# Graph neighbour aggregation followed by a ternary-weight gated feed-forward layer

A Trainium2 kernel in raw Bass, and a series of changes to it. Each change is traced through the code, then its result is given.

The first phase walks 80 slots: PE multiplies the layer-normed node tiles by the two GNN weights and sums 157 edge chunks, in 32 blocks over three PSUM banks, into the adjacency matrix a_t, while ACT, DVE and Pool evacuate banks, build one-hot operands and make the weights ternary. The second phase runs 33 feed-forward units, each split into pieces "G0" to "G3", "U0" to "U3" and, three iterations later, "D0" to "D3"; "O" pieces return the result to node rows. PE writes piece i into bank RING[i % 7], and ACT or DVE, as by_act says, takes it out, with a scale from nscale except for "O"; some ACT pieces go to d_one and Pool adds them to their accumulator or, for "O", to x_sb. Order between engines comes from semaphores: piece_ready counts PE's pieces, act_took and dve_took count the takes of each engine in the order of pieces through the table took, and d_added counts Pool's adds.

## The inputs

The reference program's inputs, by name, type and shape:

~~~text
x: float32 [1250, 512]
src: int32 [20000]
dst: int32 [20000]
L0_gnn_W_self: float32 [512, 512]
L0_gnn_W_neigh: float32 [512, 512]
L0_gnn_b: float32 [512]
L0_ffn_w_gate: float32 [1408, 512]
L0_ffn_w_up: float32 [1408, 512]
L0_ffn_w_down: float32 [512, 1408]
~~~

## The kernel

This version passes the check below. Parts that the changes do not touch are left out, as marked.

~~~python
from contextlib import ExitStack
import concourse.bass as bass
from concourse import mybir
F32 = mybir.dt.float32
F32R = mybir.dt.float32r
BF16 = mybir.dt.bfloat16
U16 = mybir.dt.uint16
I32 = mybir.dt.int32
ALU = mybir.AluOpType
ACT = mybir.ActivationFunctionType
P = 128
WIN = 50
ROUND = 12582912.0
LN_EPS = 1e-5
NORM_EPS = 1e-12
Q_EPS = 1e-5
SLOPE = 0.01
def gnn_ffn(nc, x, src, dst, w_self, w_neigh, bias, w_gate, w_up, w_down, out):
    N, D = x.shape
    E = src.shape[0]
    F = w_gate.shape[0]
    TP = 125
    NT = N // TP
    KD = D // P
    NF = F // P
    NC = -(-E // P)
    NCP = 160
    EPD = E // N
    SC = 5
    NB = 1 + NC // SC
    LASTB = N - WIN
    WINS = [(0, 14), (4, 22), (11, 31), (18, 40), (24, 50)]
    WINS_0 = [(0, 14), (4, 30)]
    WINS_N = [(8, 31), (17, 38), (26, 45), (35, 50), (45, 50)]
    HOTW = NT * max(b - a for a, b in WINS)
    assert (N, D, E, F) == (TP * NT, 512, EPD * N, 1408) and NC == 157 == 2 + SC * (NB - 1) and NT * WIN <= 512
    HOT = 7
    RW = 4 * P
    RAWS = 4
    DEG = [(0, 3), (3, 6), (6, NT)]
    DEG_SLOT = [36, 57]
    DEG_BLOCKS = [11, 20]
    CHECK, FLAG = 20, 27
    DEG_COL = 500
    TQ = 126
    CT = [(0, 3), (3, 6), (6, NT)]
    CW = 512
# ... lines 48 to 58 left out
    def place(name, shape, dt, region, offset=0):
        return nc.alloc_sbuf_tensor_at(name, shape, dt, offset=at[region] + offset)
    def small(name, shape, dt):
        width = {F32: 4, F32R: 4, I32: 4, BF16: 2, U16: 2}[dt]
        for n in shape[1:]:
            width *= n
        o = used["small"]
        used["small"] = o + -(-width // 32) * 32
        assert used["small"] <= 13184, 0
        return place(name, shape, dt, "small", o)
# ... lines 69 to 77 left out
    SB, SBS = 8, 3
    hot_src = place("hot_src", [P, SBS, SB, P], BF16, "tq_d")
    MAGS = 2
# ... lines 81 to 152 left out
    with ExitStack() as ctx:
        bank = [ctx.enter_context(nc.psum_tensor(f"bank{i}", [P, 512], F32)) for i in range(8)]
        def bf(i):
            return bank[i][:, :].bitcast(BF16)
        def sem(name):
            return ctx.enter_context(nc.semaphore(name))
        const_done = sem("const_done")
        edges_in = sem("edges_in")
        LN_GROUPS = [(0, 1), (1, 2), (2, 4), (4, NT)]
# ... lines 162 to 172 left out
        rstd = sem("rstd")
        normed = sem("normed")
        xn_T = sem("xn_T")
        xnT_done = sem("xnT_done")
        y_ready = sem("y_ready")
        z_ready = sem("z_ready")
        yhi_done = sem("yhi_done")
        ylo_done = sem("ylo_done")
        z_out = sem("z_out")
        z_done = sem("z_done")
        src_wide = sem("src_wide")
        hot_made = sem("hot_made")
        hot_used = sem("hot_used")
        zeroed = sem("zeroed")
        rows_set = sem("rows_set")
        checked = sem("checked")
        joined = sem("joined")
        block_done = sem("block_done")
        block_out = sem("block_out")
# ... lines 192 to 195 left out
        SLOTS = 8 * NT
        FIRST = 6
        def chunks_in(slot):
            def upto(s):
                return 0 if s < FIRST else min(NC, -(-NC * (s - FIRST + 1) // (SLOTS - FIRST)))
            return range(upto(slot - 1), upto(slot))
        first_chunk = [0] + [2 + SC * (k - 1) for k in range(1, NB)]
        last_chunk = [c - 1 for c in first_chunk[1:]] + [NC - 1]
        def window(c):
            k = max(k for k in range(NB) if first_chunk[k] <= c)
            return k, *(WINS_0 if k == 0 else WINS_N if k == NB - 1 else WINS)[c - first_chunk[k]]
        def chunk_used(c):
            k = window(c)[0]
            return (block_done, k + 1) if c == last_chunk[k] else (hot_used, c + 1 - k)
        def blocks_ending(slot):
            return [k for k in range(NB) if last_chunk[k] in chunks_in(slot)]
# ... lines 212 to 223 left out
        JOBS = len(job_load)
        load_end = [sum(n for _, n in loads[:l + 1]) for l in range(len(loads))]
        assert JOBS == 3 * NF * KD
        def tq_of(j):
            if j < 2 * NF * KD:
                return tq_gu[:, j // KD, (j % KD) * P:(j % KD + 1) * P]
            o, f = down_order[j - 2 * NF * KD]
            return tq_d[:, o, f * P:(f + 1) * P]
        def raw_of(j):
            l, i = job_load[j]
            return raw[:, l % RAWS, i * P:(i + 1) * P]
        def mag_of(j):
            l, i = job_load[j]
            return (mag_early if l < LOADS1 else mag_late)[:, l % MAGS, i * P:(i + 1) * P]
        LOADS1 = 2 * NF + 3
        JOBS1 = load_end[LOADS1 - 1]
        def jobs_in(slot, lag):
            def upto(s):
                return max(0, min(JOBS1, -(-JOBS1 * (s - lag + 1) // (SLOTS - 16))))
            return range(upto(slot - 1), upto(slot))
        GB, GC = 50, 32
        GK, GQ = N // GB, NCP // GC
# ... lines 246 to 266 left out
        def x1_bank(t):
            return bank[t % 2 if t < 7 else 7]
        xhi_done = sem("xhi_done")
        xlo_done = sem("xlo_done")
        NL = len(loads) - LOADS1
        def down_jobs(n):
            lo, hi = (LOADS1 + max(0, min(NL, 3 * i // 2)) for i in (n, n + 1))
            return range(load_end[lo - 1], load_end[hi - 1])
        UNITS = [(0, 0), (0, 1), (1, 0), (1, 1), (0, 2), (1, 2)]
        UNITS += [(f, c) for f in range(2, NF - 3) for c in range(3)] + [(f, c) for c in (2, 0, 1) for f in range(NF - 3, NF)]
        NU = len(UNITS)
        assert NU == 3 * NF and CT[2][1] * TQ <= CW + CT[2][0] * TQ
        unit = {fc: u for u, fc in enumerate(UNITS)}
        first_of = [min(unit[f, c] for c in range(3)) for f in range(NF)]
        last_of = [max(unit[f, c] for c in range(3)) for f in range(NF)]
        LAG = 3
        EARLY = 5
        TURN = ["G0", "U0", "D1", "G1", "U1", "D2", "G2", "U2", "D3", "G3", "U3", "D0"]
        def by_act(u, what):
            if what == "O":
                return u in (6, 8, 0, 1)
            return what in ("G0", "U0") or what == "U1" and u < EARLY or what in ("D1", "D3")[:2 if u < NU - 1 else 0]
        def width(u):
            a, b = CT[UNITS[u][1]]
            return (b - a) * TQ
        def before(u):
            f, c = UNITS[u]
            return unit.get((f - 1, c))
        turn_of = {}
        pieces = []
        FINAL = [unit[NF - 1, c] for c in (2, 0, 1)]
# ... lines 298 to 303 left out
            for u in FINAL:
                if n == {FINAL[0]: FINAL[0] + LAG + 1, FINAL[1]: NU + LAG - 2, FINAL[2]: NU + LAG - 1}[u]:
                    for t in range(*CT[UNITS[u][1]]):
                        pieces.append((t, "O"))
                        turn_of[t, "O"] = n
        index = {p: i for i, p in enumerate(pieces)}
        RING = [2, 6, 1, 0, 4, 3, 5]
        added = {}
        for p in pieces:
            if by_act(*p) and (p[1] in ("O", "U1") or p[1][0] == "D" and UNITS[p[0]][0]):
                added[p] = len(added) + 1
        out_of = {t: v for v in FINAL for t in range(*CT[UNITS[v][1]])}
        stage = {}
        slot_before = {}
        for p in added:
            o = {"D1": 0, "D3": 1, "U1": 0}[p[1]] if p[1] != "O" else len([q for q in stage if q[1] == "O"]) % 2
            same = [q for q in stage if stage[q][0] == o]
            stage[p] = (o, len(same) % 2)
            if len(same) >= 2:
                slot_before[p] = same[-2]
        took = {}
        for i, p in enumerate(pieces):
            took[p] = 1 + sum(by_act(*q) == by_act(*p) for q in pieces[:i])
        BANK7 = {(0, "U3"): ("X", 7), (1, "U1"): ("T", 1, 0), (1, "U3"): ("X", 8), (2, "U1"): ("T", 0, 1), (2, "U3"): ("X", 9),
                 (3, "U3"): ("T", 1, 1), (4, "U3"): ("T", 2, 0), (6, "U3"): ("T", 3, 0), (7, "U3"): ("T", 2, 1),
# ... lines 329 to 349 left out
        def sg_of(u):
            return (sg[:, u % 2, :] if u < NU - 1 else bank[7])[:, 0:width(u)]
        def hh_of(u):
            return (hh[:, u % 2, :] if u < NU - 1 else bank[7])[:, 0:width(u)]
        def took_sem(u, what):
            return act_took if by_act(u, what) else dve_took
        def bank_of(u, what):
            return bank[RING[index[u, what] % len(RING)]]
        def nodes_of(u):
            a, b = CT[UNITS[u][1]]
            return slice(a * TQ, b * TQ)
        def job_of(u, what):
            f, k = UNITS[u][0], int(what[1])
            return {"G": KD * f + k, "U": KD * (NF + f) + k, "D": 2 * KD * NF + down_order.index((k, f))}[what[0]]
        def general_dve(dve, any_outside):
            with dve.If(any_outside):
                dve.wait_ge(block_out, NB - 1)
                dve.wait_ge(block_done, NB)
                dve.sem_inc(gen_out, 1)
# ... lines 369 to 403 left out
        def degree_row(c):
            a, b = DEG[c]
            n = (b - a) * TP + (b - a) % 2
            for s in range(NT):
                last = nc.tensor.matmul(bank[7][0:2, 0:n], ones_r[0:TP, :], a_t[:, s, a * TP:a * TP + n],
                                        start=s == 0, stop=s == NT - 1)
            return last
        def degree_columns(c):
            a, b = DEG[c]
            for t in range(a, b):
                last = nc.tensor.matmul(bank[7][0:TP, DEG_COL + t:DEG_COL + t + 1], deg_row[0:1, (t - a) * TP:(t - a + 1) * TP],
                                        ones[0:1, 0:1], start=True, stop=True, skip_group_check=True)
            return last
        def general_pe(pe, any_outside):
            with pe.If(any_outside):
                pe.wait_ge(deg_row_out, 2)
                pe.sem_inc(gen_used, 1)
                with pe.Fori(0, GK) as k:
                    pe.wait_ge(gen_out, 1 + k)
                    for j in range(GC):
                        pe.wait_ge(gen_hot, k * (GQ * GC) + j + 1)
                        nc.tensor.matmul(bank[7][0:TP, 0:NT * GB], src_gen[:, 0:TP], hot_gen[:, 0:NT * GB],
                                         start=j == 0, stop=False, skip_group_check=True).then_inc(gen_used, 1)
                    with pe.Fori(1, GQ) as q:
                        for j in range(GC):
                            pe.wait_ge(gen_hot, (k * GQ + q) * GC + j + 1)
                            nc.tensor.matmul(bank[7][0:TP, 0:NT * GB], src_gen[:, 0:TP], hot_gen[:, 0:NT * GB],
                                             start=False, stop=False, skip_group_check=True).then_inc(gen_used, 1)
                pe.wait_ge(gen_out, 1 + GK)
                for c in range(2):
# ... lines 434 to 439 left out
        def _(sp):
            def load_x(g):
                a, b = LN_GROUPS[g]
                rows = x[a * TP:b * TP, :].rearrange("(t p) d -> p t d", p=TP)
                sp.dma_start(x_sb[0:112, a:b, :], rows[0:112]).then_inc(x_in[g], 16)
                sp.dma_start(x_sb[112:TP, a:b, :], rows[112:TP]).then_inc(x_in[g], 16)
            load_x(0)
            sp.dma_start(w_sb[:, :, 0:D], w_neigh.rearrange("(k p) n -> p k n", p=P)).then_inc(w_neigh_in, 16)
            sp.wait_ge(const_done, 1)
            for i, v in enumerate((src, dst)):
                sp.dma_start(e_i[:, 2 * i, :], v[0:P * P].rearrange("(c e) -> c e", e=P)).then_inc(edges_in, 16)
                n = E // P - P
                sp.dma_start(e_i[0:n, 2 * i + 1, :], v[P * P:(P + n) * P].rearrange("(c e) -> c e", e=P)).then_inc(edges_in, 16)
                sp.dma_start(e_i[n:n + 1, 2 * i + 1, 0:E - (P + n) * P],
                             v[(P + n) * P:E].rearrange("(c e) -> c e", c=1)).then_inc(edges_in, 16)
            load_x(1)
            sp.dma_start(w_sb[:, :, D:2 * D], w_self.rearrange("(k p) n -> p k n", p=P)).then_inc(w_self_in, 16)
            load_x(2)
            load_x(3)
            sp.dma_start(bias_b[:, :], bias.rearrange("(a n) -> a n", a=1).to_broadcast([P, D])).then_inc(bias_in, 16)
            for l, (w, n) in enumerate(loads):
                if l >= RAWS:
                    sp.wait_ge(ternary, load_end[l - RAWS])
                sp.dma_start(raw[:, l % RAWS, 0:n * P], w).then_inc(raw_in[l % RAWS], 16)
            for t, what in pieces:
                if what == "O":
                    if by_act(t, what):
                        sp.wait_ge(d_added, added[t, what])
                    else:
                        sp.wait_ge(dve_took, took[t, what])
                    sp.dma_start(out[t * TP:t * TP + 112, :], x_sb[0:112, t, :]).then_inc(out_done, 16)
                    if out_of[t] != NU - 1:
                        sp.dma_start(out[t * TP + 112:(t + 1) * TP, :], x_sb[112:TP, t, :]).then_inc(out_done, 16)
            sp.wait_ge(out_done, 32 * NT)
        @block.gpsimd
        def _(pool):
            nc.gpsimd.memset(e_i[:], -1).then_inc(const_done, 1)
            nc.gpsimd.memset(ident[:], 1.0).then_inc(const_done, 1)
            nc.gpsimd.memset(ident_b[:], 1.0).then_inc(const_done, 1)
            pool.wait_ge(const_done, 3)
            for m in (ident, ident_b):
                nc.gpsimd.affine_select(out=m[:], in_=m[:], compare_op=ALU.is_equal, fill=0.0, base=0,
                                        pattern=[[-1, P]], channel_multiplier=1).then_inc(const_done, 1)
            nc.gpsimd.memset(win0[:], 0.0).then_inc(const_done, 1)
            nc.gpsimd.iota(iota[:], pattern=[[1, 512]], base=0, channel_multiplier=0,
                           allow_small_or_imprecise_dtypes=True).then_inc(const_done, 1)
            nc.gpsimd.iota(blk0[:], pattern=[[GB, GK]], base=0, channel_multiplier=0,
                           allow_small_or_imprecise_dtypes=True).then_inc(const_done, 1)
            nc.gpsimd.memset(ones[:], 1.0).then_inc(const_done, 1)
            nc.gpsimd.memset(eps[:], LN_EPS).then_inc(const_done, 1)
            nc.gpsimd.memset(xn[:], 0.0).then_inc(const_done, 1)
            for j, (lo, hi) in enumerate(WINS):
                nc.gpsimd.iota(iota_w[j][:], pattern=[[WIN, NT], [1, hi - lo]], base=lo, channel_multiplier=0,
                               allow_small_or_imprecise_dtypes=True).then_inc(rows_set, 1)
            nc.gpsimd.memset(a_t[:, :, LASTB:N].bitcast(F32), 0.0).then_inc(zeroed, 1)
            nc.gpsimd.memset(base_f[:, 0:1], 0.0).then_inc(zeroed, 1)
# ... lines 496 to 506 left out
            nc.gpsimd.memset(least[:], 0.0).then_inc(rows_set, 1)
            pool.wait_ge(rows_set, SC + 2 * (len(WINS_0) + len(WINS_N) + SC) + 2)
            nc.gpsimd.memset(gap_w[:, 0:1], WINS_0[-1][1] - 1.0).then_inc(rows_set, 1)
            for c, k in enumerate(DEG_BLOCKS):
                nc.gpsimd.memset(least[:, k - 1:k], DEG[c][1] * TP + 1.0).then_inc(rows_set, 1)
            def scales_of(l):
                js = slice(load_end[l] - loads[l][1], load_end[l])
                pool.wait_ge(abs_done, load_end[l])
                nc.gpsimd.tensor_scalar(thr[:, js], absum[:, js], 0.5 / P, 0.5 * Q_EPS, ALU.mult, ALU.add).then_inc(scales, 1)
            for l in range(LOADS1):
                scales_of(l)
            pool.wait_ge(bias_in, 16)
            pool.wait_ge(joined, NB - 1)
            for t in range(NT):
                pool.wait_ge(z_out, t + 1)
                nc.gpsimd.tensor_tensor(z[:, t, :], z[:, t, :], bias_b[0:TP, :], ALU.add).then_inc(z_done, 1)
            for l in range(LOADS1, len(loads)):
                scales_of(l)
            nc.gpsimd.tensor_scalar(nscale[:], absum[:], 1.0 / P, Q_EPS, ALU.mult, ALU.add).then_inc(nscales, 1)
            def add_down(u, what):
                p = (u, what)
                o, slot = stage[p]
                pool.wait_ge(act_took, took[p])
                if (before(u), what) in added:
                    pool.wait_ge(d_added, added[before(u), what])
                to = acc[:, int(what[1]), nodes_of(u)]
                nc.gpsimd.tensor_tensor(to, to, d_one[:, o, slot, 0:width(u)], ALU.add).then_inc(d_added, 1)
            for n in range(NU + LAG):
                if 1 <= n < NU:
                    u = n - 1
                    w = width(u)
                    pool.wait_ge(silu_done, u + 1)
                    pool.wait_ge(dve_took, took[u, "U3"])
                    if u >= 2:
                        pool.wait_ge(hlo_done, u - 1)
                    nc.gpsimd.tensor_tensor(hh[:, u % 2, 0:w], sg[:, u % 2, 0:w], u_acc[:, u % 2, 0:w], ALU.mult).then_inc(h_done, 1)
                if (n - LAG, "D1") in added:
                    add_down(n - LAG, "D1")
                if (n, "U1") in added:
                    o, slot = stage[n, "U1"]
                    pool.wait_ge(act_took, took[n, "U1"])
                    to = u_acc[:, n % 2, 0:width(n)]
                    nc.gpsimd.tensor_tensor(to, to, d_one[:, o, slot, 0:width(n)], ALU.add).then_inc(d_added, 1)
                if 1 <= n < NU:
                    u = n - 1
                    w = width(u)
                    pool.wait_ge(hhi_done, u + 1)
                    if u >= h_slots:
                        pool.wait_ge(piece_ready, index[u - h_slots, "D0"] + 1)
                    nc.gpsimd.tensor_tensor(h_lo[:, u % h_slots, 0:w], hh[:, u % 2, 0:w], h_hi[:, u % h_slots, 0:w].bitcast(F32),
                                            ALU.subtract).then_inc(hlo_done, 1)
                if (n - LAG, "D3") in added:
                    add_down(n - LAG, "D3")
                for p in added:
                    if p[1] == "O" and turn_of[p] == n:
                        o, slot = stage[p]
                        pool.wait_ge(act_took, took[p])
                        nc.gpsimd.tensor_tensor(x_sb[:, p[0], :], x_sb[:, p[0], :], d_one[0:TP, o, slot, 0:D],
                                                ALU.add).then_inc(d_added, 1)
        @block.scalar
        def _(act):
            def layernorm_root(g, ready, var, sdev, done):
                a, b = g
                act.wait_ge(ready, b)
                nc.scalar.activation(sdev[0:TP, a:b], var[0:TP, a:b, 1], ACT.Sqrt, bias=eps[0:TP, :]).then_inc(done, 1)
            def spread_src(b):
                if b >= SBS:
                    act.wait_ge(*chunk_used(SB * (b - SBS + 1) - 1))
                n = min(SB, NC - SB * b)
                nc.scalar.activation(hot_src[:, b % SBS, 0:n, 0:TP],
                                     src_lo[:, SB * b:SB * b + n, None].to_broadcast([P, n, TP]), ACT.Copy).then_inc(src_wide, 1)
            def batches_in(slot):
                cs = chunks_in(slot + 3)
                return [c // SB for c in cs if c % SB == 0]
            def abs_of(j):
                l, i = job_load[j]
                act.wait_ge(raw_in[l % RAWS], 16 * (l // RAWS + 1))
                if i == 0 and l >= MAGS:
                    act.wait_ge(ternary, load_end[l - MAGS])
                if j == JOBS1:
                    act.wait_ge(rdeg_done, 1)
                nc.scalar.activation(mag_of(j), raw_of(j), ACT.Abs, accum_out=absum[:, j:j + 1]).then_inc(abs_done, 1)
            def degree_out(c):
                n = (DEG[c][1] - DEG[c][0]) * TP
                act.wait_ge(deg_rows, c + 1)
                nc.scalar.activation(deg_row[:, 0:n], bank[7][0:2, 0:n], ACT.Copy).then_inc(deg_row_out, 1)
            act.wait_ge(const_done, 11)
            for slot in range(SLOTS + 8):
# ... lines 595 to 604 left out
                if slot == 0:
                    nc.scalar.activation(nrm[:, 0:1], eps[:], ACT.Sqrt)
                    layernorm_root(LN_GROUPS[0], stats, mv, sd, root)
                    act.wait_ge(xn_T, 1)
                    nc.scalar.activation(xnT[:, 0, 0:KD * TP], bank[3][:, 0:KD * TP], ACT.Copy).then_inc(xnT_done, 1)
                    layernorm_root(LN_GROUPS[1], stats, mv, sd, root)
                if slot == 6:
                    layernorm_root(LN_GROUPS[2], stats, mv, sd, root)
                if slot == 11:
                    layernorm_root(LN_GROUPS[3], stats, mv, sd, root)
                if i == 6 and t < NT:
                    act.wait_ge(y_ready, t + 1)
                    nc.scalar.activation(y_hi[:, t, :], bank[4 + t % 2][0:TP, :], ACT.Copy).then_inc(yhi_done, 1)
                if i == 2 and 1 <= t <= NT:
                    act.wait_ge(z_ready, t)
                    nc.scalar.activation(z[:, t - 1, :], bank[6][0:TP, :], ACT.Copy).then_inc(z_out, 1)
                if i == 5 and t + 1 < NT:
                    act.wait_ge(xn_T, t + 2)
                    nc.scalar.activation(xnT[:, t + 1, 0:KD * TP], bank[3][:, 0:KD * TP], ACT.Copy).then_inc(xnT_done, 1)
                if slot < SLOTS:
                    for j in jobs_in(slot, 6):
                        abs_of(j)
                    for k in blocks_ending(slot):
                        if k == NB - 1:
                            continue
# ... lines 630 to 633 left out
                        else:
                            act.wait_ge(block_out, k)
                            to, cols = a_t[:, :, 1:N][:, :, bass.ds(bases[k], WIN - 1)], slice(1, WIN)
                        nc.scalar.activation(to, bank[k % 3][0:TP, 0:NT * WIN].rearrange("p (s d) -> p s d", d=WIN)[:, :, cols],
                                             ACT.Copy).then_inc(block_out, 1)
                    if slot - 1 in DEG_SLOT:
                        degree_out(DEG_SLOT.index(slot - 1))
            def root_of(t):
                act.wait_ge(stats1, t + 1)
                nc.scalar.activation(sd1[0:TP, t:t + 1], mv1[0:TP, t:t + 1, 1], ACT.Sqrt, bias=eps[0:TP, :]).then_inc(root1, 1)
            def normalize1(t):
                act.wait_ge(rstd1, 2 * t + 2)
                if t >= 2:
                    act.wait_ge(x1n_T, t - 1)
                nc.scalar.activation(xn[0:TP, t % 2, :], x_sb[:, t, :], ACT.Identity, bias=shift[0:TP, t:t + 1],
                                     scale=rs1[0:TP, t:t + 1]).then_inc(normed1, 1)
            def x1_high(t):
                act.wait_ge(x1n_T, t + 1)
                if t == 8:
                    act.wait_ge(ternary, JOBS)
                nc.scalar.activation(x1_hi[:, t, :, :].rearrange("p k s -> p (k s)"), x1_bank(t)[:, 0:KD * TQ],
                                     ACT.Copy).then_inc(xhi_done, 1)
            def ternary_out(f, down):
                act.wait_ge(t_ready, turn_T["T", f, down] + 1)
                if 2 <= f < NF - 1:
                    act.wait_ge(piece_ready, index[last_of[f - 2], "D0" if down else "U3"] + 1)
                if not down:
                    nc.scalar.activation(t_gu[:, t_slot[f], :, :].rearrange("p a d -> p (a d)"), bf(7)[:, 0:2 * D],
                                         ACT.Sign).then_inc(t_done, 1)
                else:
                    nc.scalar.activation(t_d[:, t_slot[f], :], bf(7)[:, 0:D], ACT.Sign).then_inc(t_done, 1)
            for n in range(NT):
# ... lines 666 to 686 left out
                for j in down_jobs(n):
                    abs_of(j)
            def take(u, what, to):
                if took[u, what] == 1:
                    act.wait_ge(nscales, 1)
                act.wait_ge(piece_ready, index[u, what] + 1)
                j = job_of(u, what)
                nc.scalar.activation(to, bank_of(u, what)[:, 0:width(u)], ACT.Copy, scale=nscale[:, j:j + 1]).then_inc(act_took, 1)
            for n in range(NU + LAG):
                if n < NU:
                    w = width(n)
                    if n >= 2:
                        act.wait_ge(silu_done, n - 1)
                    take(n, "G0", g_acc[:, n % 2, 0:w])
                    if n >= 2:
                        act.wait_ge(h_done, n - 1)
                    take(n, "U0", u_acc[:, n % 2, 0:w])
                if n == 0:
                    normalize1(NT - 2)
                    x1_high(7)
                if n == 1:
                    root_of(NT - 1)
                if n == 2:
                    normalize1(NT - 1)
                if 1 <= n <= NU:
                    u = n - 1
                    wu = width(u)
                    act.wait_ge(dve_took, took[u, "G3"])
                    nc.scalar.activation(sg_of(u), g_acc[:, u % 2, 0:wu], ACT.Silu).then_inc(silu_done, 1)
                for what in ("D1", "D2", "D3"):
                    v = n - LAG
                    if 0 <= v and by_act(v, what):
                        o = int(what[1])
                        if (v, what) not in added:
                            take(v, what, acc[:, o, nodes_of(v)])
                        else:
                            if (v, what) in slot_before:
                                act.wait_ge(d_added, added[slot_before[v, what]])
                            take(v, what, d_one[:, stage[v, what][0], stage[v, what][1], 0:width(v)])
                    if what == "D1" and n < NU and by_act(n, "U1"):
                        o, slot = stage[n, "U1"]
                        if (n, "U1") in slot_before:
                            act.wait_ge(d_added, added[slot_before[n, "U1"]])
                        take(n, "U1", d_one[:, o, slot, 0:width(n)])
                    if what == "D2" and n - 1 > 4 and (n - 1, "U3") in BANK7:
                        ternary_out(*BANK7[n - 1, "U3"][1:])
                    if what == "D2" and 1 <= n <= NU:
                        act.wait_ge(h_done, u + 1)
                        if u >= h_slots:
                            act.wait_ge(piece_ready, index[u - h_slots, "D0"] + 1)
                        nc.scalar.activation(h_hi[:, u % h_slots, 0:wu], hh_of(u), ACT.Copy).then_inc(hhi_done, 1)
                if n == 1:
                    ternary_out(1, 0)
# ... lines 740 to 745 left out
                for p in added:
                    if p[1] == "O" and turn_of[p] == n:
                        o, slot = stage[p]
                        if p in slot_before:
                            act.wait_ge(d_added, added[slot_before[p]])
                        act.wait_ge(piece_ready, index[p] + 1)
                        nc.scalar.activation(d_one[0:TP, o, slot, 0:D], bank_of(*p)[0:TP, :], ACT.Copy).then_inc(act_took, 1)
            for t in range(*CT[UNITS[NU - 1][1]]):
                act.wait_ge(dve_took, took[t, "O"])
                nc.scalar.dma_start(out[t * TP + 112:(t + 1) * TP, :], x_sb[112:TP, t, :]).then_inc(out_done, 16)
        @block.vector
        def _(dve):
            steps = [0]
            def link(ins):
                steps[0] += 1
                ins.then_inc(prep, 1)
                dve.wait_ge(prep, steps[0])
            def normalize(t):
                if t >= 2:
                    dve.wait_ge(xn_T, t - 1)
                nc.vector.tensor_scalar(xn[0:TP, t % 2, :], x_sb[:, t, :], mv[0:TP, t, 0:1], rs[0:TP, t:t + 1],
                                        ALU.subtract, ALU.mult).then_inc(normed, 1)
            def statistics(g):
                dve.wait_ge(x_in[LN_GROUPS.index(g)], 32)
                for t in range(*g):
                    nc.vector.bn_stats(bn[0:TP, t, :], x_sb[:, t, :]).then_inc(bn_done, 1)
                for t in range(*g):
                    dve.wait_ge(bn_done, t + 1)
                    nc.vector.bn_aggr(mv[0:TP, t, :], bn[0:TP, t, :]).then_inc(stats, 1)
            def reciprocals(i):
                a, b = LN_GROUPS[i]
                dve.wait_ge(root, i + 1)
                nc.vector.reciprocal(rs[0:TP, a:b], sd[0:TP, a:b]).then_inc(rstd, 1)
                dve.wait_ge(rstd, i + 1)
            def ternary_of(j):
                dve.wait_ge(scales, job_load[j][0] + 1)
                nc.vector.scalar_tensor_tensor(out=tq_of(j), in0=mag_of(j), scalar=thr[:, j:j + 1], in1=raw_of(j),
                                               op0=ALU.is_gt, op1=ALU.mult).then_inc(ternary, 1)
# ... lines 784 to 815 left out
            def check_windows():
                dve.wait_ge(rows_set, SC + 2 * (len(WINS_0) + len(WINS_N) + SC) + 5)
                cs = slice(0, first_chunk[NB - 2])
                link(nc.vector.tensor_tensor(win_lo[:, 0:NC], rel[:, 0:NC], win_lo[:, 0:NC], ALU.subtract))
# ... lines 820 to 837 left out
            def join(k):
                dve.wait_ge(block_out, min(k + 1, NB - 1))
                if k == NB - 1:
                    dve.wait_ge(block_done, NB)
                cols = slice(0, 1) if k < NB - 1 else slice(WINS_N[0][0], WIN)
                to = a_t[:, :, bass.ds(bases[k], 1)] if k < NB - 1 else a_t[:, :, LASTB + WINS_N[0][0]:N]
                nc.vector.tensor_tensor(to, bank[k % 3][0:TP, 0:NT * WIN].rearrange("p (s d) -> p s d", d=WIN)[:, :, cols],
                                        to.bitcast(F32), ALU.add).then_inc(joined, 1)
            for slot in range(SLOTS + 8):
                t, i = divmod(slot, 8)
                if slot == 5:
                    statistics(LN_GROUPS[2])
                if slot == 7:
                    reciprocals(2)
                if slot == 10:
                    statistics(LN_GROUPS[3])
                if slot == 12:
                    reciprocals(3)
                if i == 0 and 1 <= t and t + 1 < NT:
                    normalize(t + 1)
                if i == 2 and 1 <= t <= NT:
                    dve.wait_ge(yhi_done, t)
                    if t - 1 == NT - MAGS:
                        dve.wait_ge(ternary, JOBS1)
                    nc.vector.tensor_tensor(y_lo[:, t - 1, :], bank[4 + (t - 1) % 2][0:TP, :],
                                            y_hi[:, t - 1, :].bitcast(F32), ALU.subtract).then_inc(ylo_done, 1)
                if slot < SLOTS:
                    for c in chunks_in(slot + 1):
                        if c % SB == 0:
                            b, n = c // SB, min(SB, NC - c)
# ... lines 868 to 874 left out
                        if numbers is None:
                            numbers = iota[:, 0:NT * WIN].rearrange("p (s d) -> p s d", d=WIN)[:, :, lo:hi]
                            to = to.rearrange("p (s d) -> p s d", d=hi - lo)
                        nc.vector.tensor_scalar(to, numbers, key[:, c:c + 1], None, ALU.is_equal).then_inc(hot_made, 1)
                if slot == FIRST + 2:
                    dve.wait_ge(prep, 9)
# ... lines 881 to 896 left out
            def inverse_degrees(a, b, columns, step):
                dve.wait_ge(deg_ready, columns)
                nc.vector.tensor_scalar(rs[0:TP, a:b], bank[7][0:TP, DEG_COL + a:DEG_COL + b], 1.0, None, ALU.max).then_inc(rdeg_done, 1)
                dve.wait_ge(rdeg_done, step + 1)
                nc.vector.reciprocal(rdeg[0:TP, a:b], rs[0:TP, a:b]).then_inc(rdeg_done, 1)
                dve.wait_ge(rdeg_done, step + 2)
            inverse_degrees(0, DEG[1][1], 2, 0)
            def neighbour_sum(t):
                dve.wait_ge(n_ready, t + 1)
                dve.wait_ge(z_done, t + 1)
                nc.vector.scalar_tensor_tensor(out=z[:, t, :], in0=bank[4 + t % 2][0:TP, :], scalar=rdeg[0:TP, t:t + 1],
                                               in1=z[:, t, :], op0=ALU.mult, op1=ALU.add).then_inc(hsum, 1)
            def leak(t):
                dve.wait_ge(hsum, t + 1)
                nc.vector.scalar_tensor_tensor(out=z[:, t, :], in0=z[:, t, :], scalar=SLOPE, in1=z[:, t, :],
                                               op0=ALU.mult, op1=ALU.max).then_inc(leaky, 1)
            def residual(t, between=None):
                dve.wait_ge(norms, t + 1)
                nc.vector.tensor_scalar(nrm[0:TP, t:t + 1], nrm[0:TP, t:t + 1], NORM_EPS, None, ALU.max).then_inc(inv_done, 1)
# ... lines 916 to 920 left out
                nc.vector.scalar_tensor_tensor(out=x_sb[:, t, :], in0=z[:, t, :], scalar=inv[0:TP, t:t + 1],
                                               in1=x_sb[:, t, :], op0=ALU.mult, op1=ALU.add).then_inc(x1_done, 1)
                dve.wait_ge(x1_done, t + 1)
                nc.vector.bn_stats(bn[0:TP, t, :], x_sb[:, t, :]).then_inc(bn_done, 1)
                dve.wait_ge(bn_done, NT + t + 1)
                nc.vector.bn_aggr(mv1[0:TP, t, :], bn[0:TP, t, :]).then_inc(stats1, 1)
            def shift1(t):
                dve.wait_ge(root1, t + 1)
                nc.vector.reciprocal(rs1[0:TP, t:t + 1], sd1[0:TP, t:t + 1]).then_inc(rstd1, 1)
                dve.wait_ge(rstd1, 2 * t + 1)
                nc.vector.scalar_tensor_tensor(out=shift[0:TP, t:t + 1], in0=mv1[0:TP, t, 0:1], scalar=-1.0, in1=rs1[0:TP, t:t + 1],
                                               op0=ALU.mult, op1=ALU.mult).then_inc(rstd1, 1)
            def x1_low(t):
                dve.wait_ge(xhi_done, t + 1)
                nc.vector.tensor_tensor(x1_lo[:, t, 0:KD * TQ], x1_bank(t)[:, 0:KD * TQ],
                                        x1_hi[:, t, :, :].rearrange("p k s -> p (k s)").bitcast(F32),
                                        ALU.subtract).then_inc(xlo_done, 1)
# ... lines 938 to 952 left out
            x1_low(6)
            def take(u, what):
                w, k, j = width(u), int(what[1]), job_of(u, what)
                to = {"G": g_acc[:, u % 2, 0:w], "U": u_acc[:, u % 2, 0:w], "D": acc[:, k, nodes_of(u)]}[what[0]]
                if took[u, what] == 1:
                    dve.wait_ge(nscales, 1)
                dve.wait_ge(piece_ready, index[u, what] + 1)
                if what in ("G1", "U1"):
                    dve.wait_ge(act_took, took[u, what[0] + "0"])
                elif what == "U2" and (u, "U1") in added:
                    dve.wait_ge(d_added, added[u, "U1"])
                elif what[0] != "D":
                    dve.wait_ge(dve_took, took[u, what[0] + str(k - 1)])
                elif (before(u), what) in added:
                    dve.wait_ge(d_added, added[before(u), what])
                elif UNITS[u][0]:
                    dve.wait_ge(dve_took, took[before(u), what])
                if what[0] == "D" and UNITS[u][0] == 0:
                    nc.vector.tensor_scalar(to, bank_of(u, what)[:, 0:w], nscale[:, j:j + 1], None, ALU.mult).then_inc(dve_took, 1)
                else:
                    nc.vector.scalar_tensor_tensor(out=to, in0=bank_of(u, what)[:, 0:w], scalar=nscale[:, j:j + 1], in1=to,
                                                   op0=ALU.mult, op1=ALU.add).then_inc(dve_took, 1)
            def low_of_h(u):
                w = width(u)
                dve.wait_ge(hhi_done, u + 1)
                dve.wait_ge(hlo_done, u)
                nc.vector.tensor_tensor(h_lo[:, u % h_slots, 0:w], hh_of(u), h_hi[:, u % h_slots, 0:w].bitcast(F32),
                                        ALU.subtract).then_inc(hlo_done, 1)
            for n in range(NU + LAG):
                for what in TURN:
# ... lines 983 to 987 left out
                    if n == NU - 1 and what == "U3":
                        dve.wait_ge(silu_done, NU)
                        dve.wait_ge(dve_took, took[n, "U3"])
                        dve.wait_ge(h_done, NU - 1)
                        nc.vector.tensor_tensor(hh_of(n), sg_of(n), u_acc[:, n % 2, 0:width(n)], ALU.mult).then_inc(h_done, 1)
                    if n == NU and what == "D2":
                        low_of_h(NU - 1)
# ... lines 995 to 1000 left out
                for t, what in pieces:
                    if what == "O" and n == turn_of[t, what] and not by_act(t, what):
                        dve.wait_ge(piece_ready, index[t, what] + 1)
                        nc.vector.tensor_tensor(x_sb[:, t, :], bank_of(t, what)[0:TP, :], x_sb[:, t, :],
                                                ALU.add).then_inc(dve_took, 1)
        @block.tensor
        def _(pe):
            def transpose_xn(t, ready, to, done, n=TP):
                pe.wait_ge(ready, t + 1)
                for k in range(KD):
                    last = nc.tensor.transpose(to[:, k * n:(k + 1) * n], xn[0:n, t % 2, k * P:(k + 1) * P], ident[0:n, 0:n])
                last.then_inc(done, 1)
            def add_chunk(c):
                pe.wait_ge(hot_made, c + 1)
                k, lo, hi = window(c)
                if c == first_chunk[k] and k >= 3:
                    if k == 3:
                        pe.wait_ge(block_out, 1)
                    else:
                        pe.wait_ge(joined, k - 3)
                nc.tensor.matmul(bank[k % 3][0:TP, 0:NT * WIN].rearrange("p (s d) -> p s d", d=WIN)[:, :, lo:hi],
                                 hot_src[:, c // SB % SBS, c % SB, 0:TP],
                                 hot_dst[:, c % HOT, 0:NT * (hi - lo)].rearrange("p (s d) -> p s d", d=hi - lo),
                                 start=c == first_chunk[k], stop=c == last_chunk[k],
                                 skip_group_check=True).then_inc(block_done if c == last_chunk[k] else hot_used, 1)
            pe.wait_ge(const_done, 11)
            transpose_xn(0, normed, bank[3], xn_T)
            for slot in range(SLOTS):
# ... lines 1029 to 1037 left out
                if i == 4 and t >= 1:
                    pe.wait_ge(z_out, t)
                if slot == 4:
                    pe.wait_ge(w_self_in, 16)
# ... lines 1042 to 1061 left out
                if k == KD - 1:
                    last.then_inc(z_ready if half else y_ready, 1)
                if i == 4 and t + 1 < NT:
                    transpose_xn(t + 1, normed, bank[3], xn_T)
                for c in chunks_in(slot):
                    add_chunk(c)
                if slot in DEG_SLOT:
                    c = DEG_SLOT.index(slot)
                    pe.wait_ge(block_out, DEG_BLOCKS[c])
                    pe.wait_ge(joined, DEG_BLOCKS[c] - 1)
                    degree_row(c).then_inc(deg_rows, 1)
# ... lines 1073 to 1114 left out
            def through_bank7(e):
                i = through7.index(e)
                if through7[i - 1][0] == "T":
                    pe.wait_ge(t_done, turn_T[through7[i - 1]] + 1)
                else:
                    pe.wait_ge(xlo_done, through7[i - 1][1] + 1)
                if e[0] == "T":
                    ternary_in(e[1], e[2])
                else:
                    transpose_xn(e[1], normed1, bank[7], x1n_T, TQ)
# ... lines 1125 to 1166 left out
_INS = ["x", "src", "dst", "L0_gnn_W_self", "L0_gnn_W_neigh", "L0_gnn_b", "L0_ffn_w_gate", "L0_ffn_w_up", "L0_ffn_w_down"]
def kernel(**inputs):
# ... lines 1169 to 1173 left out
    for name in _INS:
        a = np.ascontiguousarray(inputs[name])
        arrays[f"in_{name}"] = a
        args.append(nc.dram_tensor(f"in_{name}", a.shape, mybir.dt.from_np(a.dtype), kind="ExternalInput").ap())
    shape = arrays["in_x"].shape
    args.append(nc.dram_tensor("out_x", shape, F32, kind="ExternalOutput").ap())
# ... lines 1180 to 1183 left out
~~~

## The check

Each version is built for the chip and then run in the instruction-level simulator with its race detector on. The run must end, and the outputs must be finite and agree with the reference within bounds. A version can fail by a data race (a PSUM bank conflict among them), a semaphore race, a deadlock, NaN or inf, wrong values, a read of memory that it has not written, or a refusal by the build. The simulator fills memory that was never written with NaN and refuses most reads of bytes that still belong to an earlier tile.

## Change 1, to the kernel above

~~~diff
--- before.py
+++ after.py
@@ -532,6 +532,11 @@
                 to = acc[:, int(what[1]), nodes_of(u)]
                 nc.gpsimd.tensor_tensor(to, to, d_one[:, o, slot, 0:width(u)], ALU.add).then_inc(d_added, 1)
             for n in range(NU + LAG):
+                if (n, "U1") in added:
+                    o, slot = stage[n, "U1"]
+                    pool.wait_ge(act_took, took[n, "U1"])
+                    to = u_acc[:, n % 2, 0:width(n)]
+                    nc.gpsimd.tensor_tensor(to, to, d_one[:, o, slot, 0:width(n)], ALU.add).then_inc(d_added, 1)
                 if 1 <= n < NU:
                     u = n - 1
                     w = width(u)
@@ -542,11 +547,6 @@
                     nc.gpsimd.tensor_tensor(hh[:, u % 2, 0:w], sg[:, u % 2, 0:w], u_acc[:, u % 2, 0:w], ALU.mult).then_inc(h_done, 1)
                 if (n - LAG, "D1") in added:
                     add_down(n - LAG, "D1")
-                if (n, "U1") in added:
-                    o, slot = stage[n, "U1"]
-                    pool.wait_ge(act_took, took[n, "U1"])
-                    to = u_acc[:, n % 2, 0:width(n)]
-                    nc.gpsimd.tensor_tensor(to, to, d_one[:, o, slot, 0:width(n)], ALU.add).then_inc(d_added, 1)
                 if 1 <= n < NU:
                     u = n - 1
                     w = width(u)
@@ -701,6 +701,11 @@
                     if n >= 2:
                         act.wait_ge(h_done, n - 1)
                     take(n, "U0", u_acc[:, n % 2, 0:w])
+                    if by_act(n, "U1"):
+                        o, slot = stage[n, "U1"]
+                        if (n, "U1") in slot_before:
+                            act.wait_ge(d_added, added[slot_before[n, "U1"]])
+                        take(n, "U1", d_one[:, o, slot, 0:w])
                 if n == 0:
                     normalize1(NT - 2)
                     x1_high(7)
@@ -723,11 +728,6 @@
                             if (v, what) in slot_before:
                                 act.wait_ge(d_added, added[slot_before[v, what]])
                             take(v, what, d_one[:, stage[v, what][0], stage[v, what][1], 0:width(v)])
-                    if what == "D1" and n < NU and by_act(n, "U1"):
-                        o, slot = stage[n, "U1"]
-                        if (n, "U1") in slot_before:
-                            act.wait_ge(d_added, added[slot_before[n, "U1"]])
-                        take(n, "U1", d_one[:, o, slot, 0:width(n)])
                     if what == "D2" and n - 1 > 4 and (n - 1, "U3") in BANK7:
                         ternary_out(*BANK7[n - 1, "U3"][1:])
                     if what == "D2" and 1 <= n <= NU:
@@ -959,8 +959,8 @@
                 dve.wait_ge(piece_ready, index[u, what] + 1)
                 if what in ("G1", "U1"):
                     dve.wait_ge(act_took, took[u, what[0] + "0"])
-                elif what == "U2" and (u, "U1") in added:
-                    dve.wait_ge(d_added, added[u, "U1"])
+                elif (u, what[0] + str(k - 1)) in added:
+                    dve.wait_ge(d_added, added[u, what[0] + str(k - 1)])
                 elif what[0] != "D":
                     dve.wait_ge(dve_took, took[u, what[0] + str(k - 1)])
                 elif (before(u), what) in added:
~~~

ACT's early "U1" takes move to just behind "U0", Pool's matching adds move to the head of the iteration, and the d_added branch of DVE's take now covers any predecessor in added. Two things are to be checked: whether each act_took value from took still names the same take in ACT's new order of "D1" and "U1", and whether each "D2" still follows the previous "D2" write of acc.

`took` numbers each engine's pieces in the order of `pieces`, and `TURN` lists "D1" ahead of "U1". ACT takes "G0", "U0" and "U1" in iterations 0 to 2, nine in all. For iteration 3 `took` gives "G0" 10, "U0" 11, "D1" of unit 0 12 and "U1" of unit 3 13. The moved code issues "U1" first, so act_took reaches 12 while "D1" is still unread.

"D1" of unit 0 has index 26 and lies in bank `RING[26 % 7]`, bank 3. "G3" of unit 3, index 33, reuses that bank, which `took_sem` and `took` release to PE at act_took 12. PE's write of bank 3 and ACT's read of it for `acc[:, o, nodes_of(v)]` are unordered, on the same quadrants.

For units below 32 with `UNITS[u][0]` above 0, "D2" now waits on d_added for "D1" instead of `took[before(u), "D2"]`. Unit 2, in iteration 5, still follows unit 0, because "G3" of iteration 3 waits for `took[3, "G2"]`. Unit 31 is left without a dve_took wait on unit 30, but iteration 3 is met first.

Verdict: it fails with a data race.

Result: the version failed with a data race.

~~~text
PsumBankConflict: PSUM bank conflict (core 0): PE WRITE(bank3) and the earlier Activation READ(bank3) both use PSUM bank 3, partitions 0-31, and nothing orders them: the earlier instruction is Activation instruction #292 and engine PE is only synchronized with Activation instructions through #290. Two engines may not access one 2048-byte PSUM bank within the same 32-partition quadrant at the same time, reads included and whether or not their bytes overlap (here partitions 0-127 on Activation and 0-127 on PE): the bank is one single-ported RAM per partition and the hardware does not arbitrate. On trn2 the NEFF runs to completion and NRT reports TRAINIUM_NC_ERROR_TYPE_PSUM_COLLISION (NRT_EXEC_COMPLETED_WITH_ERR, code 1004), a colliding read can return corrupted data and a colliding Activation or DVE write is mostly dropped; measured for every pairing of a PE write, an Activation read or write and a DVE read or write in one block, clean across quadrants and across banks. Order the two with a semaphore wait, or put them on different banks. (neuron-cc's scheduler fences such pairs, in a pass concourse does not run; Tile serializes the accesses to each PSUM bank.)
[cut]
~~~

## Change 2, to the kernel above

~~~diff
--- before.py
+++ after.py
@@ -285,7 +285,7 @@
         def by_act(u, what):
             if what == "O":
                 return u in (6, 8, 0, 1)
-            return what in ("G0", "U0") or what == "U1" and u < EARLY or what in ("D1", "D3")[:2 if u < NU - 1 else 0]
+            return what in ("G0", "U0") or what in ("D1", "D3")[:2 if u < NU - 1 else 0]
         def width(u):
             a, b = CT[UNITS[u][1]]
             return (b - a) * TQ
@@ -310,13 +310,13 @@
         RING = [2, 6, 1, 0, 4, 3, 5]
         added = {}
         for p in pieces:
-            if by_act(*p) and (p[1] in ("O", "U1") or p[1][0] == "D" and UNITS[p[0]][0]):
+            if by_act(*p) and (p[1] == "O" or p[1][0] == "D" and UNITS[p[0]][0]):
                 added[p] = len(added) + 1
         out_of = {t: v for v in FINAL for t in range(*CT[UNITS[v][1]])}
         stage = {}
         slot_before = {}
         for p in added:
-            o = {"D1": 0, "D3": 1, "U1": 0}[p[1]] if p[1] != "O" else len([q for q in stage if q[1] == "O"]) % 2
+            o = {"D1": 0, "D3": 1}[p[1]] if p[1] != "O" else len([q for q in stage if q[1] == "O"]) % 2
             same = [q for q in stage if stage[q][0] == o]
             stage[p] = (o, len(same) % 2)
             if len(same) >= 2:
@@ -723,11 +723,6 @@
                             if (v, what) in slot_before:
                                 act.wait_ge(d_added, added[slot_before[v, what]])
                             take(v, what, d_one[:, stage[v, what][0], stage[v, what][1], 0:width(v)])
-                    if what == "D1" and n < NU and by_act(n, "U1"):
-                        o, slot = stage[n, "U1"]
-                        if (n, "U1") in slot_before:
-                            act.wait_ge(d_added, added[slot_before[n, "U1"]])
-                        take(n, "U1", d_one[:, o, slot, 0:width(n)])
                     if what == "D2" and n - 1 > 4 and (n - 1, "U3") in BANK7:
                         ternary_out(*BANK7[n - 1, "U3"][1:])
                     if what == "D2" and 1 <= n <= NU:
@@ -959,8 +954,6 @@
                 dve.wait_ge(piece_ready, index[u, what] + 1)
                 if what in ("G1", "U1"):
                     dve.wait_ge(act_took, took[u, what[0] + "0"])
-                elif what == "U2" and (u, "U1") in added:
-                    dve.wait_ge(d_added, added[u, "U1"])
                 elif what[0] != "D":
                     dve.wait_ge(dve_took, took[u, what[0] + str(k - 1)])
                 elif (before(u), what) in added:
~~~

The early "U1" pieces go from ACT and Pool to DVE, and "U1" leaves added, stage and the special wait before "U2". Two things are to be checked: whether DVE's "U1" and "U2" are each ordered behind the previous write of u_acc through act_took and dve_took, and whether the recomputed took, added and stage agree with what each engine still issues.

`by_act` gives ACT no kinds of piece but "G0", "U0", "D1", "D3" and "O", so "U1" of every unit is a DVE piece, and DVE's `take` handles it under `what in ("G1", "U1")`. "U0" of unit 0 is ACT's second take, and "U1" waits for act_took 2, an increment carried by the write of u_acc itself. DVE's pieces of unit 0 number "G1" 1, "U1" 2, "G2" 3, "U2" 4. "U2" falls to the general branch and waits for dve_took 2, the increment of "U1". Each add into u_acc starts behind the write that it reads.

`took` is computed from `by_act`, so both counts shift together: in iteration 3 ACT issues "G0" 7, "U0" 8, "D1" 9, "D3" 10, the order of `TURN`. `added` holds no "U1", so Pool's `if (n, "U1") in added:` is never taken. Units 2, 3 and 5 get values 1 to 6, "D1" before "D3", which is how Pool adds them. Unit 5's "D1" reuses unit 2's d_one slot, and `slot_before` makes ACT wait for d_added 1. Counts and issued steps agree.

Verdict: it passes the check.

Result: the version passed the check.

## Change 3, on top of change 2

~~~diff
--- before.py
+++ after.py
@@ -179,7 +179,6 @@
         yhi_done = sem("yhi_done")
         ylo_done = sem("ylo_done")
         z_out = sem("z_out")
-        z_done = sem("z_done")
         src_wide = sem("src_wide")
         hot_made = sem("hot_made")
         hot_used = sem("hot_used")
@@ -280,7 +279,6 @@
         first_of = [min(unit[f, c] for c in range(3)) for f in range(NF)]
         last_of = [max(unit[f, c] for c in range(3)) for f in range(NF)]
         LAG = 3
-        EARLY = 5
         TURN = ["G0", "U0", "D1", "G1", "U1", "D2", "G2", "U2", "D3", "G3", "U3", "D0"]
         def by_act(u, what):
             if what == "O":
@@ -515,11 +513,6 @@
                 nc.gpsimd.tensor_scalar(thr[:, js], absum[:, js], 0.5 / P, 0.5 * Q_EPS, ALU.mult, ALU.add).then_inc(scales, 1)
             for l in range(LOADS1):
                 scales_of(l)
-            pool.wait_ge(bias_in, 16)
-            pool.wait_ge(joined, NB - 1)
-            for t in range(NT):
-                pool.wait_ge(z_out, t + 1)
-                nc.gpsimd.tensor_tensor(z[:, t, :], z[:, t, :], bias_b[0:TP, :], ALU.add).then_inc(z_done, 1)
             for l in range(LOADS1, len(loads)):
                 scales_of(l)
             nc.gpsimd.tensor_scalar(nscale[:], absum[:], 1.0 / P, Q_EPS, ALU.mult, ALU.add).then_inc(nscales, 1)
@@ -542,11 +535,6 @@
                     nc.gpsimd.tensor_tensor(hh[:, u % 2, 0:w], sg[:, u % 2, 0:w], u_acc[:, u % 2, 0:w], ALU.mult).then_inc(h_done, 1)
                 if (n - LAG, "D1") in added:
                     add_down(n - LAG, "D1")
-                if (n, "U1") in added:
-                    o, slot = stage[n, "U1"]
-                    pool.wait_ge(act_took, took[n, "U1"])
-                    to = u_acc[:, n % 2, 0:width(n)]
-                    nc.gpsimd.tensor_tensor(to, to, d_one[:, o, slot, 0:width(n)], ALU.add).then_inc(d_added, 1)
                 if 1 <= n < NU:
                     u = n - 1
                     w = width(u)
@@ -615,9 +603,6 @@
                 if i == 6 and t < NT:
                     act.wait_ge(y_ready, t + 1)
                     nc.scalar.activation(y_hi[:, t, :], bank[4 + t % 2][0:TP, :], ACT.Copy).then_inc(yhi_done, 1)
-                if i == 2 and 1 <= t <= NT:
-                    act.wait_ge(z_ready, t)
-                    nc.scalar.activation(z[:, t - 1, :], bank[6][0:TP, :], ACT.Copy).then_inc(z_out, 1)
                 if i == 5 and t + 1 < NT:
                     act.wait_ge(xn_T, t + 2)
                     nc.scalar.activation(xnT[:, t + 1, 0:KD * TP], bank[3][:, 0:KD * TP], ACT.Copy).then_inc(xnT_done, 1)
@@ -850,6 +835,11 @@
                     reciprocals(3)
                 if i == 0 and 1 <= t and t + 1 < NT:
                     normalize(t + 1)
+                if i == 1 and 1 <= t <= NT:
+                    dve.wait_ge(z_ready, t)
+                    if t == 1:
+                        dve.wait_ge(bias_in, 16)
+                    nc.vector.tensor_tensor(z[:, t - 1, :], bank[6][0:TP, :], bias_b[0:TP, :], ALU.add).then_inc(z_out, 1)
                 if i == 2 and 1 <= t <= NT:
                     dve.wait_ge(yhi_done, t)
                     if t - 1 == NT - MAGS:
@@ -898,7 +888,7 @@
             inverse_degrees(0, DEG[1][1], 2, 0)
             def neighbour_sum(t):
                 dve.wait_ge(n_ready, t + 1)
-                dve.wait_ge(z_done, t + 1)
+                dve.wait_ge(z_out, t + 1)
                 nc.vector.scalar_tensor_tensor(out=z[:, t, :], in0=bank[4 + t % 2][0:TP, :], scalar=rdeg[0:TP, t:t + 1],
                                                in1=z[:, t, :], op0=ALU.mult, op1=ALU.add).then_inc(hsum, 1)
             def leak(t):
~~~

DVE now evacuates bank[6] and adds bias_b in one step, replacing ACT's copy and Pool's add; z_done, EARLY and Pool's "U1" branch are removed. Two things are to be checked: whether DVE's wait on z_ready can be met by PE without a step that DVE issues later, and whether z_out alone orders both PE's reuse of bank[6] and neighbour_sum's read of z.

The second half of a tile starts on PE at `i == 4` and ends with `z_ready`, so z_ready reaches t in PE slot 8t - 1. DVE waits for it in slot 8t + 1. By then PE has asked DVE, among other steps that DVE issues earlier, for hot_made, whose chunks for slot s DVE makes in slot s - 1; for normed t + 1, from `normalize(t)` in slot 8t - 8 or earlier; for z_out t - 1, from slot 8t - 7; and for `joined, k - 3`, about a block that ended 11 chunks, at least five slots, before. bias_in comes from SP, which up to there waits for const_done only. PE finishes slot 8t - 1 on what DVE has already issued.

The new step reads bank[6], writes `z[:, t - 1, :]` and carries the z_out increment, once for each t from 1 to 10, in slots 9 to 81 of 88. PE's `pe.wait_ge(z_out, t)` precedes the next tile's second half, so the bank is rewritten only after that read; ACT no longer reads it in this phase. z is complete with bias_b in one instruction, and `neighbour_sum` waits for z_out t + 1, that very write. Pool's deleted "U1" branch tested an `added` that holds no "U1".

Verdict: it passes the check.

Result: the version passed the check.

## Change 4, on top of change 2

~~~diff
--- before.py
+++ after.py
@@ -280,7 +280,6 @@
         first_of = [min(unit[f, c] for c in range(3)) for f in range(NF)]
         last_of = [max(unit[f, c] for c in range(3)) for f in range(NF)]
         LAG = 3
-        EARLY = 5
         TURN = ["G0", "U0", "D1", "G1", "U1", "D2", "G2", "U2", "D3", "G3", "U3", "D0"]
         def by_act(u, what):
             if what == "O":
@@ -542,11 +541,6 @@
                     nc.gpsimd.tensor_tensor(hh[:, u % 2, 0:w], sg[:, u % 2, 0:w], u_acc[:, u % 2, 0:w], ALU.mult).then_inc(h_done, 1)
                 if (n - LAG, "D1") in added:
                     add_down(n - LAG, "D1")
-                if (n, "U1") in added:
-                    o, slot = stage[n, "U1"]
-                    pool.wait_ge(act_took, took[n, "U1"])
-                    to = u_acc[:, n % 2, 0:width(n)]
-                    nc.gpsimd.tensor_tensor(to, to, d_one[:, o, slot, 0:width(n)], ALU.add).then_inc(d_added, 1)
                 if 1 <= n < NU:
                     u = n - 1
                     w = width(u)
@@ -1007,9 +1001,8 @@
                 pe.wait_ge(hot_made, c + 1)
                 k, lo, hi = window(c)
                 if c == first_chunk[k] and k >= 3:
-                    if k == 3:
-                        pe.wait_ge(block_out, 1)
-                    else:
+                    pe.wait_ge(block_out, k - 2)
+                    if k > 3:
                         pe.wait_ge(joined, k - 3)
                 nc.tensor.matmul(bank[k % 3][0:TP, 0:NT * WIN].rearrange("p (s d) -> p s d", d=WIN)[:, :, lo:hi],
                                  hot_src[:, c // SB % SBS, c % SB, 0:TP],
~~~

In add_chunk, PE now waits on block_out for every block from the fourth on, with joined as before, while EARLY and Pool's "U1" branch are deleted. Two things are to be checked: whether block_out reaches k - 2 without needing the matmul that waits for it, and whether nothing that remains uses EARLY or needs Pool's "U1" add.

ACT raises block_out once for each block but the last, so k - 2 means that blocks 0 to k - 3 have been copied. Block k writes `bank[k % 3]`, which block k - 3 used. Joins run for blocks 1 to NB - 1, NB - 1 in all, so joined reaches k - 3 through the join of block k - 3. That join itself begins with `dve.wait_ge(block_out, min(k + 1, NB - 1))`, which for block k - 3 is the value k - 2. For k above 3 PE therefore asks for a count that joined already required; for k = 3 the value is 1, which the old line also named. The last chunk of block k - 3 stands 11 chunks ahead of block k on PE, so its copy needs no matmul of block k.

In the version it starts from, `by_act` does not read EARLY, and `added` admits only "O" and "D" pieces. `(n, "U1") in added` is false for all 33 units, so the deleted lines issued no add and no d_added increment. "U1" reaches u_acc through DVE's `take`, behind act_took for "U0", and Pool's product waits for `took[u, "U3"]`, the last of the four parts.

Verdict: it passes the check.

Result: the version passed the check.

## Change 5, to the kernel above

~~~diff
--- before.py
+++ after.py
@@ -959,8 +959,6 @@
                 dve.wait_ge(piece_ready, index[u, what] + 1)
                 if what in ("G1", "U1"):
                     dve.wait_ge(act_took, took[u, what[0] + "0"])
-                elif what == "U2" and (u, "U1") in added:
-                    dve.wait_ge(d_added, added[u, "U1"])
                 elif what[0] != "D":
                     dve.wait_ge(dve_took, took[u, what[0] + str(k - 1)])
                 elif (before(u), what) in added:
~~~

The d_added wait before DVE's "U2" is deleted, so that "U2" takes the general dve_took branch. Two things are to be checked: whether "U2" reads u_acc only after Pool has added d_one to it for units below EARLY, and whether took[u, "U1"], as a value of dve_took, stands for the completion of "U1" in every unit.

"U1" of units 0 to 4 goes through d_one: ACT takes it, and Pool adds it to u_acc with an increment of d_added. "U2" on DVE reads and rewrites the same u_acc. Its remaining waits are piece_ready, raised by PE, and dve_took, raised by DVE. Neither depends on Pool's add, so the order behind that add is gone.

`took` counts pieces with the same `by_act`. For unit 0 ACT's pieces are "G0" 1, "U0" 2, "U1" 3, so "U2" now waits for dve_took 3. DVE's pieces of unit 0 are "G1" 1, "G2" 2, "U2" 3. At "U2" dve_took is 2, and the third increment belongs to the waiting instruction itself. Only DVE raises dve_took, and its queue is in order, so it stands still.

ACT then stops in iteration 1 at `root_of(NT - 1)`, ahead of Silu, since DVE raises stats1 to 10 only at the end of its iteration 0, and Pool stops at silu_done 1. Unit 1 holds a second fault: its wait, 6, is met by its own "G1", so "U2" would race with Pool's add. DVE never gets past unit 0, and the run deadlocks.

Verdict: it deadlocks.

Result: the version deadlocked.

~~~text
DeadlockException: Deadlock detected!
simulate(): machine quiescent with 12 timeline(s) still parked — deadlock:
  Core 0: DVE waits for an instruction of its own.
  The program has branches, so an instruction said to be still to come may never run.
  Core 0: DVE is stuck at I-3795 (TensorScalarPtr, kernel.py:971): dve_took (Sem167) is 2 and must be >= 3. DVE I-3795 (TensorScalarPtr, kernel.py:971) would add 1, but DVE is stuck at it; 264 more instructions would add to it.
  Core 0: PE is stuck at I-5801 (EventSemaphore, just before kernel.py:1080): xlo_done (Sem164) is 7 and must be >= 8. DVE I-3813 (TensorTensor, kernel.py:935) would add 1, but comes 10 instructions after I-3795, where DVE is stuck; 2 more instructions would add to it.
[cut]
~~~

## Change 6, to the kernel above

~~~diff
--- before.py
+++ after.py
@@ -723,11 +723,6 @@
                             if (v, what) in slot_before:
                                 act.wait_ge(d_added, added[slot_before[v, what]])
                             take(v, what, d_one[:, stage[v, what][0], stage[v, what][1], 0:width(v)])
-                    if what == "D1" and n < NU and by_act(n, "U1"):
-                        o, slot = stage[n, "U1"]
-                        if (n, "U1") in slot_before:
-                            act.wait_ge(d_added, added[slot_before[n, "U1"]])
-                        take(n, "U1", d_one[:, o, slot, 0:width(n)])
                     if what == "D2" and n - 1 > 4 and (n - 1, "U3") in BANK7:
                         ternary_out(*BANK7[n - 1, "U3"][1:])
                     if what == "D2" and 1 <= n <= NU:
~~~

ACT's take of the early "U1" pieces into d_one is deleted, while by_act, added and Pool's add are unchanged. Two things are to be checked: whether every piece that by_act gives to ACT still has a take that increments act_took, and whether the d_one slot that Pool adds to u_acc holds that unit's "U1".

`by_act` still gives ACT "U1" of units 0 to 4, and `took` still counts them: "G0" 1, "U0" 2, "U1" 3 for unit 0, then "G0" of unit 1 as 4. With the take deleted, ACT's third increment is that of "G0" of unit 1. PE can deliver this piece: index 8 lies in bank `RING[1]`, bank 6, whose former piece, "U0" of unit 0, has been taken. act_took 3 is thus reached without any "U1".

Pool in iteration 0 waits for `took[n, "U1"]`, which is 3, and adds `d_one[:, o, slot, 0:width(n)]` to u_acc. `stage[0, "U1"]` is (0, 0), and the deleted take was the one that fills this slot; the first "D1" to pass through d_one is unit 2's, in iteration 5. Nothing has written this slot as d_one, and the check refuses most reads of bytes that were never written or that still belong to an earlier tile, Pool's read here among them. On a chip Pool would add whatever those bytes hold.

A second fault follows: act_took stops at 4, below the 6 that Pool awaits in iteration 1 for "U1" of unit 1. That wait lies in iteration 1, behind this read.

Verdict: it reads memory that it has not written, or goes out of bounds.

Result: the version read memory that it had not written, or went out of bounds.

~~~text
RuntimeError: Attempt to read data for sbuf tensor d_one_91 (id: 48) accessed memory that's potentially conflicting with
  - a_t_77 (line 60, 
~~~

## Change 7, to the kernel above

~~~diff
--- before.py
+++ after.py
@@ -701,6 +701,11 @@
                     if n >= 2:
                         act.wait_ge(h_done, n - 1)
                     take(n, "U0", u_acc[:, n % 2, 0:w])
+                    if by_act(n, "U1"):
+                        o, slot = stage[n, "U1"]
+                        if (n, "U1") in slot_before:
+                            act.wait_ge(d_added, added[slot_before[n, "U1"]])
+                        take(n, "U1", d_one[:, o, slot, 0:w])
                 if n == 0:
                     normalize1(NT - 2)
                     x1_high(7)
~~~

ACT gains a take of each early "U1" piece directly behind "U0", and the existing take behind "D1" stays. Two things are to be checked: whether act_took rises once for each piece that took counts, so that its waiters see the intended take, and whether each ACT write of a d_one slot is ordered against Pool's read of that slot.

`took` counts "U1" of unit 0 once, as ACT's third take, and its index 3 puts it in bank `RING[3]`, bank 0. The new take behind "U0" raises act_took to 3. Through `took_sem` and `took` that value releases bank 0 to index 10, "G1" of unit 1, since 10 % 7 is 3. ACT goes on with `normalize1(NT - 2)` and `x1_high(7)`, and in the "D1" turn takes "U1" of unit 0 again.

This second take waits for piece_ready 4, long since met, and for nothing that concerns piece 10. PE's write of piece 10 and ACT's read of bank 0 are unordered on the same quadrants, which the PSUM page of the Trainium skill calls a collision. act_took is also one too high here: "G0" of unit 1 makes it 5 where `took` says 4.

Pool's add waits for act_took 3, met by the first take, and reads slot (0, 0) of d_one. The second take writes that slot with no d_added wait, because (0, "U1") is not in `slot_before`. This second fault sits in the same ACT instruction, which reads bank 0 before it writes d_one.

Verdict: it fails with a data race.

Result: the version failed with a data race.

~~~text
PsumBankConflict: PSUM bank conflict (core 0): Activation READ(bank0) and the earlier PE WRITE(bank0) both use PSUM bank 0, partitions 0-31, and nothing orders them: the earlier instruction is PE instruction #587 and engine Activation is only synchronized with PE instructions through #581. Two engines may not access one 2048-byte PSUM bank within the same 32-partition quadrant at the same time, reads included and whether or not their bytes overlap (here partitions 0-127 on PE and 0-127 on Activation): the bank is one single-ported RAM per partition and the hardware does not arbitrate. On trn2 the NEFF runs to completion and NRT reports TRAINIUM_NC_ERROR_TYPE_PSUM_COLLISION (NRT_EXEC_COMPLETED_WITH_ERR, code 1004), a colliding read can return corrupted data and a colliding Activation or DVE write is mostly dropped; measured for every pairing of a PE write, an Activation read or write and a DVE read or write in one block, clean across quadrants and across banks. Order the two with a semaphore wait, or put them on different banks. (neuron-cc's scheduler fences such pairs, in a pass concourse does not run; Tile serializes the accesses to each PSUM bank.)
[cut]
~~~
